# Spare pad rows sent by four Pool scatters that also prime the row-sent semaphores, with a longer rolled cross-attention loop

A Trainium2 kernel in raw Bass, reviewed for correctness before it was run.

## The reference

~~~python
import numpy as np
import jax
import jax.numpy as jnp
def _softmax(x, axis=-1):
    return jax.nn.softmax(x, axis=axis)
def _gelu(x):
    return jax.nn.gelu(x, approximate=True)
def _silu(x):
    return jax.nn.silu(x)
def _sigmoid(x):
    return jax.nn.sigmoid(x)
def _layernorm(x, axis=-1, eps=1e-05):
    m = jnp.mean(x, axis=axis, keepdims=True)
    v = jnp.var(x, axis=axis, keepdims=True)
    return (x - m) / jnp.sqrt(v + eps)
def _scatter_add(tgt, idx, src, axis=0):
    return tgt.at[idx].add(src)
def _segment_sum(src, seg, n):
    return jax.ops.segment_sum(src, seg, n)
kernel_name = 'mk_decoder_preln_d1_seqx_r8_05e152'
def setup_inputs(seed: int=0):
    np.random.seed(seed)
    _w = jnp.asarray
    def _rec_inputs():
        import jax
        import jax.numpy as jnp
        _rk = jax.random.key(seed)
        x = 7.22e-05 + 1 * jax.random.normal(jax.random.fold_in(_rk, 1), (32, 128, 128), jnp.float32)
        _lenS = 128 - jax.random.randint(jax.random.fold_in(_rk, 7), (32,), 0, max(1, 128 // 4) + 1, jnp.int32)
        _lenS2 = 128 - jax.random.randint(jax.random.fold_in(_rk, 8), (32,), 0, max(1, 128 // 4) + 1, jnp.int32)
        _ctx_1024P = jax.random.normal(jax.random.fold_in(_rk, 11), (32, 16, 128), jnp.float32)
        _ctx_1024c = jax.random.dirichlet(jax.random.fold_in(_rk, 511), 0.3 * jnp.ones((16,), jnp.float32), (32, 128))
        _ctx_1024t = jnp.einsum('bsk,bkd->bsd', _ctx_1024c, _ctx_1024P)
        _ctx_1024t = _ctx_1024t * jax.lax.rsqrt(jnp.mean(jnp.square(_ctx_1024t)) + 1e-12) * 0.953939
        ctx_1024 = 4.13588e-05 + 0.999923 * (_ctx_1024t + 0.3 * jax.random.normal(jax.random.fold_in(_rk, 611), (32, 128, 128), jnp.float32))
        return (x, ctx_1024)
    x, ctx_1024 = _rec_inputs()
    def _L0_attn_setup():
        import jax, jax.numpy as jnp
        import numpy as np
        import math
        DIM = 128
        NUM_HEADS = 16
        HEAD_DIM = DIM // NUM_HEADS
        WINDOW = 32
        def _apply_rotary(x, cos, sin):
            d = x.shape[-1] // 2
            x1, x2 = (x[..., :d], x[..., d:])
            return jnp.concatenate([x1 * cos - x2 * sin, x2 * cos + x1 * sin], axis=-1)
        key = jax.random.key(seed)
        k1, k2, k3 = jax.random.split(key, 3)
        B, T = (2, 256)
        x = jax.random.normal(k1, (B, T, DIM), dtype=jnp.float32)
        w_qkv = jax.random.normal(k2, (3 * DIM, DIM), dtype=jnp.float32) * (1.0 / math.sqrt(DIM))
        w_out = jax.random.normal(k3, (DIM, DIM), dtype=jnp.float32) * (1.0 / math.sqrt(DIM))
        return {'x': x, 'w_qkv': w_qkv, 'w_out': w_out}
    _L0_attn_all = _L0_attn_setup()
    _L0_attn_in = {k: v for k, v in _L0_attn_all.items() if k in ('w_qkv', 'w_out')}
    del _L0_attn_all
    def _L0_xattn_setup():
        import jax, jax.numpy as jnp
        import numpy as np
        B, S, D, H, W = (2, 512, 128, 16, 16)
        HD = D // H
        key = jax.random.key(seed)
        ks = jax.random.split(key, 10)
        std = 0.02
        mk_w = lambda k: jax.random.normal(k, (D, D), jnp.float32) * std
        mk_b = lambda k: jax.random.normal(k, (D,), jnp.float32) * std
        return {'query': jax.random.normal(ks[0], (B, S, D), jnp.float32), 'kv': jax.random.normal(ks[1], (B, S, D), jnp.float32), 'Wq': mk_w(ks[2]), 'bq': mk_b(ks[3]), 'Wk': mk_w(ks[4]), 'bk': mk_b(ks[5]), 'Wv': mk_w(ks[6]), 'bv': mk_b(ks[7]), 'Wo': mk_w(ks[8]), 'bo': mk_b(ks[9]), 'is_causal': 1}
    _L0_xattn_all = _L0_xattn_setup()
    _L0_xattn_in = {k: v for k, v in _L0_xattn_all.items() if k in ('Wq', 'bq', 'Wk', 'bk', 'Wv', 'bv', 'Wo', 'bo')}
    del _L0_xattn_all
    def _L0_ffn_setup():
        import jax, jax.numpy as jnp
        import numpy as np
        TOP_K = 2
        key = jax.random.key(seed)
        k0, k1, k2, k3 = jax.random.split(key, 4)
        B, T, C, E, F = (4, 256, 128, 8, 512)
        x = jax.random.normal(k0, (B, T, C), dtype=jnp.float32)
        gate_w = jax.random.normal(k1, (C, E), dtype=jnp.float32) * 0.02
        w1 = jax.random.normal(k2, (E, C, F), dtype=jnp.float32) * 0.02
        w2 = jax.random.normal(k3, (E, F, C), dtype=jnp.float32) * 0.02
        return {'x': x, 'gate_w': gate_w, 'w1': w1, 'w2': w2}
    _L0_ffn_all = _L0_ffn_setup()
    _L0_ffn_in = {k: v for k, v in _L0_ffn_all.items() if k in ('gate_w', 'w1', 'w2')}
    del _L0_ffn_all
    return {'x': x, 'ctx_1024': ctx_1024, 'L0_attn_w_qkv': _L0_attn_in['w_qkv'], 'L0_attn_w_out': _L0_attn_in['w_out'], 'L0_xattn_Wq': _L0_xattn_in['Wq'], 'L0_xattn_bq': _L0_xattn_in['bq'], 'L0_xattn_Wk': _L0_xattn_in['Wk'], 'L0_xattn_bk': _L0_xattn_in['bk'], 'L0_xattn_Wv': _L0_xattn_in['Wv'], 'L0_xattn_bv': _L0_xattn_in['bv'], 'L0_xattn_Wo': _L0_xattn_in['Wo'], 'L0_xattn_bo': _L0_xattn_in['bo'], 'L0_ffn_gate_w': _L0_ffn_in['gate_w'], 'L0_ffn_w1': _L0_ffn_in['w1'], 'L0_ffn_w2': _L0_ffn_in['w2']}
def reference(x, ctx_1024, L0_attn_w_qkv, L0_attn_w_out, L0_xattn_Wq, L0_xattn_bq, L0_xattn_Wk, L0_xattn_bk, L0_xattn_Wv, L0_xattn_bv, L0_xattn_Wo, L0_xattn_bo, L0_ffn_gate_w, L0_ffn_w1, L0_ffn_w2):
    import jax
    import jax.numpy as jnp
    def _L0_attn_ref(x, w_qkv, w_out):
        import jax, jax.numpy as jnp
        import numpy as np
        import math
        DIM = 128
        NUM_HEADS = 16
        HEAD_DIM = DIM // NUM_HEADS
        WINDOW = 32
        def _apply_rotary(x, cos, sin):
            d = x.shape[-1] // 2
            x1, x2 = (x[..., :d], x[..., d:])
            return jnp.concatenate([x1 * cos - x2 * sin, x2 * cos + x1 * sin], axis=-1)
        B, T, C = x.shape
        H, Dh = (NUM_HEADS, HEAD_DIM)
        qkv = (x @ w_qkv.T).reshape(B, T, 3, H, Dh)
        q, k, v = (qkv[:, :, 0], qkv[:, :, 1], qkv[:, :, 2])
        q = jnp.transpose(q, (0, 2, 1, 3))
        k = jnp.transpose(k, (0, 2, 1, 3))
        v = jnp.transpose(v, (0, 2, 1, 3))
        inv_freq = 1.0 / 10000.0 ** (jnp.arange(0, Dh, 2, dtype=jnp.float32) / Dh)
        t = jnp.arange(T, dtype=jnp.float32)
        freqs = jnp.einsum('i,j->ij', t, inv_freq)
        cos, sin = (jnp.cos(freqs), jnp.sin(freqs))
        q = _apply_rotary(q, cos, sin)
        k = _apply_rotary(k, cos, sin)
        scale = 1.0 / math.sqrt(Dh)
        attn = jnp.einsum('bhqd,bhkd->bhqk', q, k) * scale
        i = jnp.arange(T)[:, None]
        j = jnp.arange(T)[None, :]
        allowed = (j <= i) & (i - j < WINDOW)
        attn = jnp.where(allowed, attn, -jnp.inf)
        attn = jax.nn.softmax(attn, axis=-1)
        out = jnp.einsum('bhqk,bhkd->bhqd', attn, v)
        out = jnp.transpose(out, (0, 2, 1, 3)).reshape(B, T, C)
        return out @ w_out.T
    def _L0_xattn_ref(query, kv, Wq, bq, Wk, bk, Wv, bv, Wo, bo, is_causal):
        import jax, jax.numpy as jnp
        import numpy as np
        B, S, D, H, W = (2, 512, 128, 16, 16)
        HD = D // H
        b, s, d = query.shape
        def split_heads(x):
            return x.reshape(b, s, H, HD).transpose(0, 2, 1, 3)
        Q = split_heads(query @ Wq.T + bq)
        K = split_heads(kv @ Wk.T + bk)
        V = split_heads(kv @ Wv.T + bv)
        pad = W - 1
        Kp = jnp.pad(K, ((0, 0), (0, 0), (pad, 0), (0, 0)))
        Vp = jnp.pad(V, ((0, 0), (0, 0), (pad, 0), (0, 0)))
        idx = jnp.arange(s)[:, None] + jnp.arange(W)[None, :]
        Kw = Kp[:, :, idx]
        Vw = Vp[:, :, idx]
        scores = jnp.einsum('bhsd,bhswd->bhsw', Q, Kw) / np.sqrt(HD).astype(np.float32)
        if is_causal:
            mask = jnp.arange(W)[None, :] <= jnp.arange(s)[:, None]
            scores = jnp.where(mask[None, None], scores, -jnp.inf)
        attn = jax.nn.softmax(scores, axis=-1)
        out = jnp.einsum('bhsw,bhswd->bhsd', attn, Vw)
        out = out.transpose(0, 2, 1, 3).reshape(b, s, d)
        return out @ Wo.T + bo
    def _L0_ffn_ref(x, gate_w, w1, w2):
        import jax, jax.numpy as jnp
        import numpy as np
        TOP_K = 2
        E = gate_w.shape[-1]
        probs = jax.nn.softmax(x @ gate_w, axis=-1)
        topw, topi = jax.lax.top_k(probs, TOP_K)
        topw = topw / topw.sum(axis=-1, keepdims=True)
        combine = (jax.nn.one_hot(topi, E, dtype=x.dtype) * topw[..., None]).sum(axis=-2)
        def body(acc, params):
            w1_i, w2_i, cw = params
            h = jax.nn.gelu(x @ w1_i, approximate=False)
            return (acc + cw[..., None] * (h @ w2_i), None)
        acc0 = jnp.zeros_like(x)
        out, _ = jax.lax.scan(body, acc0, (w1, w2, jnp.moveaxis(combine, -1, 0)))
        return out
    x = x + _L0_attn_ref(_layernorm(x, axis=-1), L0_attn_w_qkv, L0_attn_w_out)
    x = x + _L0_xattn_ref(_layernorm(x, axis=-1), ctx_1024, L0_xattn_Wq, L0_xattn_bq, L0_xattn_Wk, L0_xattn_bk, L0_xattn_Wv, L0_xattn_bv, L0_xattn_Wo, L0_xattn_bo, 1)
    x = x + _L0_ffn_ref(_layernorm(x, axis=-1), L0_ffn_gate_w, L0_ffn_w1, L0_ffn_w2)
    return x
_drawn_inputs = setup_inputs
def setup_inputs(seed=0):
    import zlib
    import numpy as np
    out = dict(_drawn_inputs(seed))
    spreads = {}
    factors = {'L0_xattn_Wq': 8.0,
     'L0_xattn_bq': 64.0,
     'L0_xattn_Wk': 8.0,
     'L0_xattn_bk': 64.0,
     'L0_xattn_bv': 8.0}
    for name, (base, spread) in spreads.items():
        noise = np.random.default_rng([zlib.crc32(name.encode()), seed]).standard_normal(out[name].shape)
        drawn = base * np.exp(spread * noise) if base else spread * noise
        out[name] = jnp.asarray(drawn.astype(out[name].dtype))
    for name, factor in factors.items():
        out[name] = (out[name] * factor).astype(out[name].dtype)
    return out
~~~

## The kernel before

This version passed the check below.

Parts that the change does not touch are left out, as marked.

~~~python
import math
from itertools import zip_longest
import numpy as np
import concourse.bass as bass
from concourse import mybir
P = 128
B = 32
HEADS, HD = 16, 8
BLK = 32
NBLK = P // BLK
G = 4
NG = HEADS // G
WIN = 2 * BLK
CROSS_FROM = 16
CHUNKS = 2 * NG
VD = HD + 1
VROW = G * VD
HALF = NG // 2
SELF_WINDOW, CROSS_WINDOW = 32, 16
SCALE = 1.0 / math.sqrt(HD)
EPS = 1e-5
MASKED = -1e30
E, F, TOPK = 8, 512, 2
FC = F // P
TOKENS = B * P
CAP = TOKENS + P
ROW = P + 4
BLOCKS = (TOKENS * TOPK + E * (P - 1)) // P
U = 8
C_IDENT = 0
C_COS = C_IDENT + P
C_SIN = C_COS + P
C_MASKS = C_SIN + P
C_HEAD = C_MASKS + 4 * WIN
C_BEFORE = C_HEAD + G
C_IOTA = C_BEFORE + P
C_ROWNO = C_IOTA + E
C_REGION = C_ROWNO + 1
C_END = C_REGION + E
BLOCK_ORDER = (0, 2, 1, 3)
SELF_ORDER = (np.arange(HEADS)[:, None, None] * HD + np.arange(HD // 2)[None, :, None] + np.arange(2)[None, None, :] * (HD // 2)).reshape(-1)
# ... lines 42 to 69 left out
def build(nc, x_in, ctxT_in, consts_in, wself_in, wcross_in, cols_in, rows_in, gate_in, w1_in, w2_in, out):
    from contextlib import ExitStack
    F32, BF16, I32, U32 = mybir.dt.float32, mybir.dt.bfloat16, mybir.dt.int32, mybir.dt.uint32
    ALU, ACT, AX = mybir.AluOpType, mybir.ActivationFunctionType, mybir.AxisListType
    ctx = ExitStack()
    with ctx:
        def sb(name, shape, dt=F32):
            return ctx.enter_context(nc.sbuf_tensor(name, shape, dt))
        def pb(name):
            return ctx.enter_context(nc.psum_tensor(name, [P, 512], F32))
        def sem(name):
            return ctx.enter_context(nc.semaphore(name))
        sent = nc.dram_tensor("sent_rows", [(E + 1) * CAP, ROW], F32, kind="Internal").ap()
        results = nc.dram_tensor("expert_results", [TOPK * TOKENS, P], F32, kind="Internal").ap()
# ... lines 84 to 122 left out
        p_scores = ctx.enter_context(nc.psum_tensor("p_scores", [P, HEADS, P], F32))
# ... lines 124 to 166 left out
        CH = 4
# ... lines 168 to 179 left out
        s_raw = sem("qk_copied")
        s_swap = [sem(f"qk_swapped{i}") for i in range(2)]
        s_spread = sem("qk_spread")
        s_scores, s_max, s_shifted = sem("scores_made"), sem("max_made"), sem("scores_shifted")
        s_rows_w, s_bvo, s_bvo_sb, s_bias = sem("bias_rows_loaded"), sem("bv_out_in_psum"), sem("bv_out_made"), sem("out_bias_made")
        s_probs, s_pTraw, s_pT = sem("probs_made"), sem("probsT_in_psum"), sem("probsT_made")
        s_vraw, s_v = sem("v_in_psum"), sem("v_made")
        s_attraw, s_inv, s_att = sem("att_in_psum"), sem("sums_inverted"), sem("att_made")
        s_aTraw, s_aT, s_proj, s_res = sem("attT_in_psum"), sem("attT_made"), sem("proj_in_psum"), sem("x_updated")
        s_st3, s_xn3, s_x3Traw, s_x3T = sem("stats3_made"), sem("xn3_made"), sem("x3T_in_psum"), sem("x3T_made")
        s_rows, s_gate, s_ratio = sem("rows_filled"), sem("gate_in_psum"), sem("ratio_made")
        s_choose, s_onehot, s_placed = sem("choosing_steps"), sem("onehot_made"), sem("places_in_psum")
        s_place, s_slot, s_begun = sem("placing_steps"), sem("slots_made"), sem("begin_moved")
        s_sent = [sem(f"rows_sent{i}") for i in range(4)]
        s_pads, s_padsent, s_table, s_tab = sem("pads_made"), sem("pads_sent"), sem("table_steps"), sem("table_made")
        s_block, s_blockT = sem("table_on_partitions"), sem("table_in_psum")
        s_got = [sem(f"rows_got{i}") for i in range(U)]
        s_back = [sem(f"results_sent{i}") for i in range(U)]
        s_gTraw, s_gT, s_up, s_gelu = sem("gotT_in_psum"), sem("gotT_made"), sem("hidden_in_psum"), sem("hidden_made")
        s_w1_now, s_w2_now, s_down, s_y = sem("w1_copied"), sem("w2_copied"), sem("y_in_psum"), sem("y_weighted")
        s_read = [sem(f"results_read{i}") for i in range(B // CH)]
        s_plain = sem("waits_standing_alone")
        s_sum, s_sum_pool, s_out = sem("results_added"), sem("results_added_by_pool"), sem("out_written")
        block = ctx.enter_context(nc.Block())
        def cv(at, n):
            return consts[:, at:at + n]
        def x_of(n):
            return x[:, bass.ts(n, P)]
        ident = cv(C_IDENT, P)
        def natural(tile):
            return tile.rearrange("p (lo hi k) -> p hi lo k", lo=2, k=BLK)
        def group_cols(tile, g):
            return tile.rearrange("p (r g d) -> p r g d", g=G, d=HD)[:, :, g, :]
        FIRST = -5
        SELF_FIRST = -6
        TURN = 4
        LOOP_FROM = (2, 8)
        LAST = (B, B + 5)
        LAST_SENDS = {B - 1: [B - 6], B: [B - 5], B + 1: [B - 4, B - 3], B + 3: [B - 2, B - 1]}
        def emit(*steps_at_once):
            for _ in zip_longest(*steps_at_once):
                pass
        def attend(eng, self_step, cross_step):
            def looped(step, first, loop_from, end):
                turns = (B - 5 - loop_from) // TURN
                for c in range(first, loop_from):
                    emit(step(0, c))
                with eng.Fori(0, turns) as h:
                    for c in range(loop_from, loop_from + TURN):
                        emit(step(h, c))
                for c in range(loop_from + TURN * turns, end):
                    emit(step(0, c))
            looped(self_step, SELF_FIRST, LOOP_FROM[0], B + FIRST)
            eng.wait_ge(s_w, 16 * 4)
            for c in range(B + FIRST, LAST[0] + 1):
                emit(self_step(0, c), cross_step(0, c - B))
            looped(cross_step, LAST[0] + 1 - B, LOOP_FROM[1], LAST[1] + 1)
        def runs(h, c, lead):
            return not isinstance(h, int) or 0 <= c + lead < B
        def wait(eng, s, value):
            if not isinstance(value, int) or value > 0:
                eng.wait_ge(s, value)
        def plain(eng):
            eng.sem_inc(s_plain, 1)
        POOL_CHUNKS = (2, 5)
        DVE_CHUNKS = tuple(t for t in range(B // CH) if t not in POOL_CHUNKS)
        def add_results(eng, compute, chunks, s_added):
            for m, t in enumerate(chunks):
                part = x[:, t * CH * P:(t + 1) * CH * P].rearrange("p (b d) -> p b d", d=P)
                eng.wait_ge(s_read[t], 16)
                for k in range(TOPK):
                    if k:
                        eng.wait_ge(s_added, TOPK * m + k)
                    compute.tensor_tensor(part, part, back[:, t, :, k, :], ALU.add).then_inc(s_added, 1)
        def send_pads(eng, experts):
            eng.wait_ge(s_pads, 3)
            for e in experts:
                first = eng.value_load(region_end[0:1, e:e + 1], min_val=e * CAP, max_val=(e + 1) * CAP - P)
                eng.dma_start(sent[bass.ds(first, P), :], pad_row[:, :]).then_inc(s_padsent, 16)
        @block.sync
        def _(sp):
            xv = x_in.rearrange("b s d -> s b d")
            xs = x[:, :].rearrange("p (b d) -> p b d", d=P)
            sp.dma_start(xs[:, 0:4, :], xv[:, 0:4, :]).then_inc(s_x[0], 16)
            sp.dma_start(wself[:, :], wself_in).then_inc(s_wself, 16)
            for b in (4, 11, 18, 25):
                sp.dma_start(xs[:, b:b + 7, :], xv[:, b:b + 7, :]).then_inc(s_x[1], 16)
            for slot in range(2):
                sp.dma_start(ctxT[:, slot, :], ctxT_in[slot]).then_inc(s_ctx[slot], 16)
            sp.wait_ge(s_pads, 2)
            sp.dma_start(sent[E * CAP:E * CAP + P, :], pad_row[:, :]).then_inc(s_padsent, 16)
            PART = E * F // (B // 2)
            with sp.Fori(0, B // 2) as h:
                for slot in range(2):
                    sp.wait_ge(s_raw, 2 * h + (slot + 1))
                    for odd in range(2):
                        sp.dma_start(swapped[odd::2, slot, :, :], raw[1 - odd::2, slot, :, :]).then_inc(s_swap[slot], 16)
                    weights, source = ((w1, w1_in), (w2, w2_in))[slot]
                    part = bass.ds(h * PART, PART)
                    sp.dma_start(weights[:, part], source[:, part]).then_inc(s_moe_w, 16)
            with sp.Fori(1, B // 2) as h:
              for slot in range(2):
                  sp.wait_ge(s_vraw, 2 * h + (B + slot - 1))
                  sp.dma_start(ctxT[:, slot, :], ctxT_in[bass.ds(2 * h + slot, 1)].rearrange("o p t -> (o p) t")).then_inc(s_ctx[slot], 16)
            send_pads(sp, range(E // 2))
            for slot in range(U):
                sp.wait_ge(s_back[slot], 16 * len(range(slot, BLOCKS, U)))
            rv = results.rearrange("(s t n) d -> s t (n d)", s=P, t=B // CH)
            ov = out.rearrange("b s d -> s b d")
            for t in range(B // CH):
                sp.dma_start(back[:, t, :, :, :].rearrange("p b k d -> p (b k d)"), rv[:, t, :]).then_inc(s_read[t], 16)
            for t in range(B // CH):
                if t in POOL_CHUNKS:
                    sp.wait_ge(s_sum_pool, TOPK * (POOL_CHUNKS.index(t) + 1))
                else:
                    sp.wait_ge(s_sum, TOPK * (DVE_CHUNKS.index(t) + 1))
                sp.dma_start(ov[:, t * CH:(t + 1) * CH, :], xs[:, t * CH:(t + 1) * CH, :]).then_inc(s_out, 16)
            sp.wait_ge(s_out, 16 * (B // CH))
        def attention(kind):
            base = B * kind
# ... lines 300 to 306 left out
            def exists(h, c, lead):
                return not isinstance(h, int) or 0 <= base + c + lead < 2 * B
            def folds_bias(h, c):
                return not own and isinstance(h, int) and c == FIRST
            def pe_step(h, c):
                def at(lead):
# ... lines 313 to 415 left out
                if folds_bias(h, c):
                    v_bank_read()
                    nc.tensor.matmul(p_bvo, bvcol[:, 0:1].to_broadcast([P, P]), wo, start=True, stop=True).then_inc(s_bvo, 1)
                yield
                if runs(h, c, 0):
# ... lines 421 to 534 left out
            def pool_step(h, c):
                def count(lead):
                    return TURN * h + (c + lead + base)
                if folds_bias(h, c):
                    nc.gpsimd.wait_ge(s_bvo_sb, 1)
                    nc.gpsimd.tensor_tensor(rows[:, P:2 * P], rows[:, P:2 * P], bv_out[:, :], ALU.add).then_inc(s_bias, 1)
                    nc.gpsimd.wait_ge(s_bias, 1)
                if own and runs(h, c, 2):
                    n = count(2)
                    slot = (c + 2) % 2
                    wait(nc.gpsimd, s_qk, n)
                    nc.gpsimd.wait_ge(s_swap[slot], 16 * TURN * h + 32 * ((c + 2) // 2 + 1))
                    plain(nc.gpsimd)
                    nc.gpsimd.tensor_tensor(turned_sin[:, :, :], swapped[:, slot, :, :], cv(C_SIN, P).unsqueeze(1).to_broadcast([P, 2, P]), ALU.mult).then_inc(s_rot, 1)
                if runs(h, c, 2):
                    n = count(2)
                    nc.gpsimd.wait_ge(s_qk, n + 1)
                    wait(nc.gpsimd, s_scores, 2 * n)
                    nc.gpsimd.tensor_tensor(k_heads[:, :, BLK:], qk[:, 1:2, :].to_broadcast([P, G, P]),
                                            cv(C_HEAD, G).unsqueeze(2).to_broadcast([P, G, P]), ALU.mult).then_inc(s_spread, 1)
                if not own and (not isinstance(h, int) or c < B):
                    route_pool(h, c, [c - 6])
                yield
                if not own and runs(h, c, 4):
                    nc.gpsimd.wait_ge(s_xn, count(4) + 1)
                    nc.gpsimd.tensor_tensor(x_of(TURN * h + (c + 4)), x_of(TURN * h + (c + 4)), rows[:, P:2 * P], ALU.add).then_inc(s_bo, 1)
                yield
                if runs(h, c, 5 + ahead) or (not own and runs(h, c, -1)):
                    n = count(5 + ahead)
                    both = 1 if own else 2
                    nc.gpsimd.wait_ge(s_mv, n + 1)
                    if exists(h, c, 4 + ahead):
                        wait(nc.gpsimd, s_xn, n)
                    if not own and runs(h, c, -2):
                        nc.gpsimd.wait_ge(s_xn3, TURN * h + (c - 1))
                    nc.gpsimd.tensor_tensor(var_eps[:, 0:both], mean_var[:, 0:both, 1:2].squeeze(2),
                                            eps[:, 0:1].to_broadcast([P, both]), ALU.add).then_inc(s_ve, 1)
                    nc.gpsimd.wait_ge(s_ve, n + 1)
                    nc.gpsimd.tensor_tensor(rstd[:, 0:both], var_eps[:, 0:both], minus_half[:, 0:1].to_broadcast([P, both]), ALU.pow).then_inc(s_rstd, 1)
                if not own and isinstance(h, int) and c in LAST_SENDS:
                    route_pool(h, c, LAST_SENDS[c])
            def add_result(h, c):
                if runs(h, c, -1):
                    n = TURN * h + (c - 1 + base)
                    nc.vector.wait_ge(s_proj, n + 1)
                    if not own:
                        nc.vector.wait_ge(s_bo, n - base + 1)
                    nc.vector.tensor_tensor(x_of(TURN * h + (c - 1)), x_of(TURN * h + (c - 1)), p_proj, ALU.add).then_inc(s_res, 1)
            def normalise(h, c):
                norm_now, norm3_now = runs(h, c, 4 + ahead), not own and runs(h, c, -2)
# ... lines 585 to 596 left out
            def turn_qk(h, c):
# ... lines 598 to 600 left out
                nc.vector.wait_ge(s_raw, n + 1)
                nc.vector.tensor_tensor(turned_cos[:, :, :], raw[:, (c + 2) % 2, :, :], cv(C_COS, P).unsqueeze(1).to_broadcast([P, 2, P]), ALU.mult).then_inc(s_cos, 1)
                nc.vector.wait_ge(s_cos, n + 1)
                nc.vector.wait_ge(s_rot, n + 1)
                plain(nc.vector)
                nc.vector.tensor_tensor(qk[:, :, :], turned_cos[:, :, :], turned_sin[:, :, :], ALU.add).then_inc(s_qk, 1)
            def dve_step(h, c):
                def at(lead):
# ... lines 609 to 629 left out
                yield
                if runs(h, c, 5 + ahead) or (not own and runs(h, c, -1)):
                    n = count(5 + ahead)
                    if isinstance(h, int):
                        wait(nc.vector, s_rstd, n)
                    if runs(h, c, 5 + ahead):
                        if own and isinstance(h, int) and c == -2:
                            nc.vector.wait_ge(s_x[1], 64)
                        if isinstance(h, int):
                            plain(nc.vector)
                        nc.vector.bn_stats(stats[:, 0, :], x_of(at(5 + ahead))).then_inc(s_stats, 1)
# ... lines 641 to 651 left out
                        a = nc.vector.bn_aggr(mean_var[:, 1, :], stats[:, 1, :])
                    a.then_inc(s_mv, 1)
                yield
                if runs(h, c, 0):
                    n = count(0)
                    nc.vector.wait_ge(s_attraw, n + 1)
                    heads = p_att.rearrange("p (h v) -> p h v", v=VD)
                    nc.vector.reciprocal(inv_sum[:, :, :], heads[:, :, HD:VD]).then_inc(s_inv, 1)
                    nc.vector.wait_ge(s_inv, n + 1)
                    nc.vector.tensor_tensor(att[:, :].rearrange("p (h d) -> p h d", d=HD), heads[:, :, 0:HD],
                                            inv_sum[:, :, :].to_broadcast([P, HEADS, HD]), ALU.mult).then_inc(s_att, 1)
            return pe_step, act_step, pool_step, dve_step
        def n_is_first(n):
            return isinstance(n, int) and n == 0
        CHOOSE_STEPS, PLACE_STEPS = 6, 8
        def choosing(h, c):
            if c % 2 == 0 and runs(h, c, -4):
                return True, TURN // 2 * h + (c - 4) // 2
            return False, None
        def placing(h, c):
            if c % 2 == 1 and runs(h, c, -5):
                return True, TURN // 2 * h + (c - 5) // 2
            return False, None
        def route_pe(h, c):
            n = TURN * h + (c - 3)
            if runs(h, c, -3):
                nc.tensor.wait_ge(s_x3T, n + 1)
                if isinstance(h, int) and c > B:
                    nc.tensor.wait_ge(s_res, 2 * B)
                if c % 2 == 0:
                    wait(nc.tensor, s_begun, TURN // 2 * h + (c - 4) // 2)
# ... lines 683 to 687 left out
            if now:
# ... lines 689 to 691 left out
                for g in range(2 * TOPK):
                    mm = nc.tensor.matmul(p_place[:, (g + 1) * E:], ones_bf[:, :],
                                          onehot[:, g:g + 1, :].to_broadcast([P, 2 * TOPK - g, E]), start=False, stop=(g == 2 * TOPK - 1),
                                          skip_group_check=True)
                mm.then_inc(s_placed, 1)
        def route_bank(eng, h, c):
            now, pair = choosing(h, c)
            if now:
                eng.wait_ge(s_choose, CHOOSE_STEPS * pair + 1)
            now, pair = placing(h, c)
            if now:
                eng.wait_ge(s_begun, pair + 1)
        def route_act(h, c):
            if runs(h, c, -2):
                n = TURN * h + (c - 2)
                nc.scalar.wait_ge(s_x3Traw, n + 1)
                wait(nc.scalar, s_gate, n)
                nc.scalar.copy(x3T[:, :], p_x3T).then_inc(s_x3T, 1)
        def fill_rows(h, c):
            if runs(h, c, -4):
                n = TURN * h + (c - 4)
                t = c % 4
                if not isinstance(h, int) or c - 4 >= 4:
                    nc.scalar.wait_ge(s_sent[t], 32 * h + 32 * ((c - 4) // 4))
                nc.scalar.wait_ge(s_xn3, n + 1)
                nc.scalar.copy(row[:, t, :, 0:P], xn3[:, t:t + 1, :].to_broadcast([P, TOPK, P])).then_inc(s_rows, 1)
        def ratio_act(h, c):
            now, pair = choosing(h, c)
            if now:
                nc.scalar.wait_ge(s_choose, CHOOSE_STEPS * pair + 3)
                wait(nc.scalar, s_place, PLACE_STEPS * pair - PLACE_STEPS + 4)
                for t in range(2):
                    a = nc.scalar.activation(ratio[:, t, :], top[:, t, 0:1], ACT.Exp, bias=top[:, t, 1:2], scale=-1.0)
                a.then_inc(s_ratio, 1)
        def route_pool(h, c, tiles):
            for tile in tiles:
                if isinstance(h, int) and not 0 <= tile < B:
                    continue
                t = tile % 4
                nc.gpsimd.wait_ge(s_slot, TURN // 2 * h + tile // 2 + 1)
                nc.gpsimd.wait_ge(s_rows, TURN * h + tile + 1)
                plain(nc.gpsimd)
                for k in range(TOPK):
                    nc.gpsimd.indirect_dma_start(out=sent, out_offset=bass.IndirectOffsetOnAxis(ap=slot_u[:, t, k:k + 1], axis=0),
                                                 in_=row[:, t, k, :], in_offset=None).then_inc(s_sent[t], 16)
        def route_dve_bank(h, c):
            V = nc.vector
# ... lines 739 to 743 left out
            if now:
                V.wait_ge(s_placed, pair + 1)
                wait(V, s_begun, pair)
                V.tensor_tensor(place[:, :, :], begin[:, :].unsqueeze(1).to_broadcast([P, 2 * TOPK, E]),
                                p_place[:, 0:2 * TOPK * E].rearrange("p (g e) -> p g e", e=E), ALU.add).then_inc(s_place, 1)
                V.wait_ge(s_place, PLACE_STEPS * pair + 1)
                V.tensor_tensor(begin[:, :], begin[:, :], p_total, ALU.add).then_inc(s_begun, 1)
        def route_dve(h, c):
            V = nc.vector
            now, pair = choosing(h, c)
            if now:
# ... lines 755 to 768 left out
                done(V.tensor_copy(top_atf[:, :, :], top_at[:, :, 0:TOPK]))
                needs(6)
                wait(V, s_placed, pair)
                V.tensor_tensor(onehot[:, 0:2 * TOPK, :], cv(C_IOTA, E).unsqueeze(1).to_broadcast([P, 2 * TOPK, E]),
                                top_atf[:, :, :].rearrange("p t k -> p (t k)").unsqueeze(2).to_broadcast([P, 2 * TOPK, E]),
                                ALU.is_equal).then_inc(s_onehot, 1)
            now, pair = placing(h, c)
            if now:
                def done(op):
                    op.then_inc(s_place, 1)
                def needs(j):
                    V.wait_ge(s_place, PLACE_STEPS * pair + j)
                V.wait_ge(s_ratio, pair + 1)
                done(V.tensor_scalar(ratio1[:, :, :], ratio[:, :, :], 1.0, None, ALU.add))
                half = slice((c - 5) % 4, (c - 5) % 4 + 2)
                if not isinstance(h, int) or c - 5 >= 4:
                    for t in range(half.start, half.stop):
                        V.wait_ge(s_sent[t], 32 * h + 32 * ((c - 5) // 4))
                needs(2)
                done(V.reciprocal(row[:, half, 0, P:P + 1], ratio1[:, :, :]))
                needs(3)
                done(V.tensor_tensor(row[:, half, 1, P:P + 1], row[:, half, 0, P:P + 1], ratio[:, :, :], ALU.mult))
                needs(1)
                V.wait_ge(s_onehot, pair + 1)
                done(V.tensor_tensor(mine[:, :, :], place[:, :, :], onehot[:, 0:2 * TOPK, :], ALU.mult))
                done(V.tensor_copy(row[:, half, :, P + 1:P + 2].squeeze(3), result_no[:, :, :]))
                needs(5)
                done(V.tensor_reduce(slot_f[:, :], mine[:, :, :], AX.X, ALU.add))
                needs(6)
                done(V.tensor_scalar(result_no[:, :, :], result_no[:, :, :], float(2 * TOPK), None, ALU.add))
                needs(8)
                V.tensor_copy(slot_u[:, half, :].rearrange("p t k -> p (t k)"), slot_f[:, :]).then_inc(s_slot, 1)
        def route_table():
            V = nc.vector
# ... lines 803 to 808 left out
            V.wait_ge(s_begun, B // 2)
            V.tensor_copy(region_end[:, :], taken).then_inc(s_pads, 1)
            chain(V.tensor_tensor(nblocks[:, :], taken, cv(C_REGION, E), ALU.subtract))
            chain(V.tensor_scalar(count_i[:, :], nblocks[:, :], float(P - 1), None, ALU.add))
            chain(V.tensor_scalar(nblocks_i[:, :], count_i[:, :], 7, None, ALU.arith_shift_right))
            chain(V.tensor_copy(ends[:, 0, :], nblocks_i[:, :]))
            for s_, step in enumerate((1, 2, 4)):
                V.tensor_copy(ends[:, s_ + 1, 0:step], ends[:, s_, 0:step])
                chain(V.tensor_tensor(ends[:, s_ + 1, step:E], ends[:, s_, step:E], ends[:, s_, 0:E - step], ALU.add))
            chain(V.tensor_scalar(skip[:, :], ends[:, 0, :], -float(P), float(CAP), ALU.mult, ALU.add))
            number = consts[:, C_ROWNO:C_ROWNO + 1]
            chain(V.tensor_tensor(past[:, 0, :], number.to_broadcast([P, E]), ends[:, 3, :], ALU.is_ge))
            V.tensor_tensor(past[:, 1, :], past[:, 0, :], skip[:, :], ALU.mult).then_inc(s_table, 1)
            count[0] += 1
            V.wait_ge(s_table, count[0])
            chain(V.tensor_reduce(block_sum[:, :], past[:, :, :], AX.X, ALU.add))
            V.tensor_scalar(block_f[:, 0:1], block_sum[:, 0:1], float(E - 1), float(F), ALU.min, ALU.mult).then_inc(s_table, 1)
            count[0] += 1
            chain(V.scalar_tensor_tensor(out=block_f[:, 1:2], in0=number, scalar=float(P), in1=block_sum[:, 1:2], op0=ALU.mult, op1=ALU.add))
            V.tensor_scalar(block_f[:, 1:2], block_f[:, 1:2], float(E * CAP), None, ALU.min).then_inc(s_block, 1)
            V.wait_ge(s_blockT, 1)
            V.tensor_copy(block_tab[0:1, :, :], p_block[0:1, :].rearrange("p (w b) -> p w b", w=2)[:, :, 0:BLOCKS]).then_inc(s_tab, 1)
# ... lines 831 to 835 left out
        LEAD = 6
# ... lines 837 to 851 left out
        def table_at(which, i):
            return block_tab[0:1, which, bass.ds(i, 1)]
        def expert_pe(h, c, _):
            n = U * h + c
# ... lines 856 to 877 left out
        def first_row(i):
            return nc.scalar.value_load(table_at(1, i), min_val=0, max_val=E * CAP)
        def read_rows(h, c, lead, first=None):
            slot = (c + lead) % U
            n = U * h + (c + lead)
            if not isinstance(h, int) or c + lead >= U:
                nc.scalar.wait_ge(s_y, n + 1 - U)
            if first is None:
                first = first_row(n)
            nc.scalar.dma_start(got[:, slot, :], sent[bass.ds(first, P), :]).then_inc(s_got[slot], 16)
        def expert_act(h, c, _):
            n = U * h + c
            if isinstance(h, int) and c <= 0:
                if c == -2:
                    firsts = [first_row(i) for i in range(3)]
                    for t in range(4):
                        nc.scalar.wait_ge(s_sent[t], 16 * TOPK * B // 4)
                    nc.scalar.wait_ge(s_padsent, 16 * (E + 1))
                    for i in range(3):
                        read_rows(0, 0, i, firsts[i])
                else:
                    for i in range(2 * c + 5, 2 * c + 7):
                        read_rows(0, 0, i)
            elif block_there(h, c, LEAD):
                read_rows(h, c, LEAD)
            if block_there(h, c, 0):
                half = c % 2
                nc.scalar.wait_ge(s_up, n + 1)
                wait(nc.scalar, s_down, n - 1)
                nc.scalar.activation(hidden[:, half, :], p_hidden[half][:, :], ACT.Gelu).then_inc(s_gelu, 1)
            if block_there(h, c, 2):
                nc.scalar.wait_ge(s_gTraw, n + 3)
                nc.scalar.copy(gotT[:, c % 2, :], p_gotT[c % 2]).then_inc(s_gT, 1)
        def expert_dve(h, c, cols):
# ... lines 912 to 916 left out
            if block_there(h, c, 2):
                at = col(2)
                wait(nc.vector, s_up, n + 1)
                nc.vector.tensor_copy(w1_now[:, c % 2, :], w1[:, bass.ds(at, F)]).then_inc(s_w1_now, 1)
            if block_there(h, c, -1):
                slot = (c - 1) % U
                nc.vector.wait_ge(s_down, n)
                if not isinstance(h, int) or c - 1 >= U:
                    nc.vector.wait_ge(s_back[slot], 16 * h + 16 * ((c - 1) // U))
                nc.vector.wait_ge(s_got[slot], 16 * h + 16 * ((c - 1) // U + 1))
                nc.vector.tensor_copy(result_at[:, slot:slot + 1], got[:, slot, P + 1:P + 2])
                nc.vector.tensor_scalar(weighted[:, slot, :], p_y[(c - 1) % 2], got[:, slot, P:P + 1], None, ALU.mult).then_inc(s_y, 1)
            if block_there(h, c, 1):
                at = col(1)
                wait(nc.vector, s_down, n)
                nc.vector.tensor_copy(w2_now[:, (c + 1) % 2, :], w2[:, bass.ds(at, F)]).then_inc(s_w2_now, 1)
        def expert_pool(h, c, _):
            n = U * h + c
            if block_there(h, c, -1):
                slot = (c - 1) % U
                nc.gpsimd.wait_ge(s_y, n)
                plain(nc.gpsimd)
                nc.gpsimd.indirect_dma_start(out=results, out_offset=bass.IndirectOffsetOnAxis(ap=result_at[:, slot:slot + 1], axis=0),
                                             in_=weighted[:, slot, :], in_offset=None,
                                             bounds_check=TOPK * TOKENS - 1, oob_is_err=False).then_inc(s_back[slot], 16)
        kinds = [attention(0), attention(1)]
        @block.tensor
        def _(pe):
# ... lines 945 to 952 left out
            for _ in range(18):
                nc.tensor.matmul(p_qk[:, :], ident_bf[:, :], before_bf[:, :].unsqueeze(1).to_broadcast([P, 4, P]), start=True, stop=True)
            expert_steps(pe, expert_pe)
        @block.scalar
        def _(act):
# ... lines 958 to 963 left out
            act.wait_ge(s_wself, 16)
            for t in range(2):
                nc.scalar.copy(wpaired[:, t, :].rearrange("p (h d e) -> p h d e", d=HD // 2, e=2),
                               wself[:, 2 * t * P:(2 * t + 1) * P].rearrange("p (h e d) -> p h d e", d=HD // 2, e=2)).then_inc(s_paired, 1)
            attend(act, kinds[0][1], kinds[1][1])
            nc.scalar.activation(hidden[0:1, 0, 0:1], eps[0:1, 0:1], ACT.Gelu)
            send_pads(act, range(E // 2, E))
            act.wait_ge(s_tab, 1)
            expert_steps(act, expert_act)
        @block.gpsimd
        def _(pool):
            nc.gpsimd.memset(k_heads[:, :, :], 0.0).then_inc(s_zero, 1)
            pool.wait_ge(s_consts, 16)
            pool.wait_ge(s_const, 8)
            pool.wait_ge(s_zero, 6)
            attend(pool, kinds[0][2], kinds[1][2])
            expert_steps(pool, expert_pool)
            add_results(pool, nc.gpsimd, POOL_CHUNKS, s_sum_pool)
        @block.vector
        def _(dve):
            nc.vector.memset(eps[:, :], EPS).then_inc(s_const, 1)
            nc.vector.memset(minus_half[:, :], -0.5).then_inc(s_const, 1)
            nc.vector.memset(ones_bf[:, :], 1.0).then_inc(s_const, 1)
            nc.vector.memset(onehot[:, 2 * TOPK:, :], 0.0).then_inc(s_const, 1)
            nc.vector.memset(values[:, :, :, :, :, :], 0.0).then_inc(s_zero, 1)
            dve.wait_ge(s_zero, 2)
            every = values[:, :, :, :, :, :].rearrange("p s b r g v -> p (s b r) g v")
            for g in range(G):
                nc.vector.memset(every[g * BLK:(g + 1) * BLK, :, g, HD:VD], 1.0).then_inc(s_zero, 1)
            nc.vector.memset(mean_var[:, :, :], 1.0)
            nc.vector.memset(row[:, :, :, P + 2:ROW], 0.0)
            nc.vector.memset(pad_row[:, :], 0.0).then_inc(s_pads, 1)
            dve.wait_ge(s_consts, 16)
            nc.vector.tensor_copy(ident_bf[:, :], ident).then_inc(s_const, 1)
            nc.vector.tensor_scalar(minus_ident_bf[:, :], ident, -1.0, None, ALU.mult).then_inc(s_const, 1)
            nc.vector.tensor_copy(masks_bf[:, :, :, :].rearrange("p n f k -> p (n f k)"), cv(C_MASKS, 4 * WIN)).then_inc(s_const, 1)
            nc.vector.tensor_copy(before_bf[:, :], cv(C_BEFORE, P)).then_inc(s_const, 1)
            nc.vector.tensor_copy(begin[:, :], cv(C_REGION, E)).then_inc(s_const, 1)
            rowno = consts[:, C_ROWNO:C_ROWNO + 1]
            for t in range(2):
                for k in range(TOPK):
                    nc.vector.tensor_scalar(result_no[:, t, k:k + 1], rowno, float(B * TOPK), float(t * TOPK + k), ALU.mult, ALU.add).then_inc(s_const, 1)
            dve.wait_ge(s_pads, 1)
            nc.vector.tensor_scalar(pad_row[:, P + 1:P + 2], rowno, float(TOPK * TOKENS), None, ALU.add).then_inc(s_pads, 1)
            dve.wait_ge(s_const, 13)
            dve.wait_ge(s_x[0], 16)
            attend(dve, kinds[0][3], kinds[1][3])
            route_table()
            dve.wait_ge(s_moe_w, 16 * B)
            dve.wait_ge(s_tab, 1)
            expert_steps(dve, expert_dve)
            add_results(dve, nc.vector, DVE_CHUNKS, s_sum)
def laid_out(i):
    f = lambda a: np.asarray(a)
    qkv, wo = f(i["L0_attn_w_qkv"]), f(i["L0_attn_w_out"])
    half = np.arange(P).reshape(HEADS, 2, HD // 2)[:, ::-1].reshape(-1)
    q, k, v = qkv[0:P], qkv[P:2 * P], qkv[2 * P:]
    order = np.concatenate([np.arange(b * BLK, (b + 1) * BLK) for b in BLOCK_ORDER])
    c = np.ascontiguousarray
    return {
        "x_in": c(f(i["x"])),
        "ctxT_in": c(f(i["ctx_1024"])[:, order].transpose(0, 2, 1)),
        "consts_in": shape_constants(),
        "wself_in": c(np.concatenate([q.T, q[half].T, k.T, k[half].T, v.T, wo.T], axis=1)),
        "wcross_in": c(np.concatenate([f(i["L0_xattn_W" + s]).T for s in "qkvo"], axis=1)),
        "cols_in": c(np.stack([f(i["L0_xattn_bq"]), f(i["L0_xattn_bk"])], axis=1)),
        "rows_in": c(np.concatenate([f(i["L0_xattn_bv"]), f(i["L0_xattn_bo"])])),
        "gate_in": c(f(i["L0_ffn_gate_w"])),
# ... lines 1032 to 1034 left out
def kernel(**inputs):
# ... lines 1036 to 1039 left out
    args = [nc.dram_tensor(n, a.shape, mybir.dt.from_np(a.dtype), kind="ExternalInput").ap() for n, a in arrays.items()]
    out = nc.dram_tensor("out", (B, P, P), mybir.dt.float32, kind="ExternalOutput").ap()
# ... lines 1042 to 1045 left out
~~~

## The change

The spare block of pad rows at `E * CAP` moves from one SP transfer to four indirect transfers that Pool issues at the start, one on each `s_sent[t]`. Each semaphore then begins at `FIRST_SENT = 16`. The waits before a `row` slot is refilled therefore need no special case for first use: they are always `FIRST_SENT + 32 * h + 32 * (...)`. This lets the rolled cross loop start at step 6 instead of 8, which leaves fewer unrolled steps.

~~~diff
--- before.py
+++ after.py
@@ -191,8 +191,9 @@
         s_choose, s_onehot, s_placed = sem("choosing_steps"), sem("onehot_made"), sem("places_in_psum")
         s_place, s_slot, s_begun = sem("placing_steps"), sem("slots_made"), sem("begin_moved")
         s_sent = [sem(f"rows_sent{i}") for i in range(4)]
         s_pads, s_padsent, s_table, s_tab = sem("pads_made"), sem("pads_sent"), sem("table_steps"), sem("table_made")
+        s_unused = sem("unused_rows_numbered")
         s_block, s_blockT = sem("table_on_partitions"), sem("table_in_psum")
         s_got = [sem(f"rows_got{i}") for i in range(U)]
         s_back = [sem(f"results_sent{i}") for i in range(U)]
         s_gTraw, s_gT, s_up, s_gelu = sem("gotT_in_psum"), sem("gotT_made"), sem("hidden_in_psum"), sem("hidden_made")
@@ -212,9 +213,9 @@
             return tile.rearrange("p (r g d) -> p r g d", g=G, d=HD)[:, :, g, :]
         FIRST = -5
         SELF_FIRST = -6
         TURN = 4
-        LOOP_FROM = (2, 8)
+        LOOP_FROM = (2, 6)
         LAST = (B, B + 5)
         LAST_SENDS = {B - 1: [B - 6], B: [B - 5], B + 1: [B - 4, B - 3], B + 3: [B - 2, B - 1]}
         def emit(*steps_at_once):
             for _ in zip_longest(*steps_at_once):
@@ -265,10 +266,8 @@
             for b in (4, 11, 18, 25):
                 sp.dma_start(xs[:, b:b + 7, :], xv[:, b:b + 7, :]).then_inc(s_x[1], 16)
             for slot in range(2):
                 sp.dma_start(ctxT[:, slot, :], ctxT_in[slot]).then_inc(s_ctx[slot], 16)
-            sp.wait_ge(s_pads, 2)
-            sp.dma_start(sent[E * CAP:E * CAP + P, :], pad_row[:, :]).then_inc(s_padsent, 16)
             PART = E * F // (B // 2)
             with sp.Fori(0, B // 2) as h:
                 for slot in range(2):
                     sp.wait_ge(s_raw, 2 * h + (slot + 1))
@@ -663,8 +662,9 @@
             return pe_step, act_step, pool_step, dve_step
         def n_is_first(n):
             return isinstance(n, int) and n == 0
         CHOOSE_STEPS, PLACE_STEPS = 6, 8
+        FIRST_SENT = 16
         def choosing(h, c):
             if c % 2 == 0 and runs(h, c, -4):
                 return True, TURN // 2 * h + (c - 4) // 2
             return False, None
@@ -710,10 +710,9 @@
         def fill_rows(h, c):
             if runs(h, c, -4):
                 n = TURN * h + (c - 4)
                 t = c % 4
-                if not isinstance(h, int) or c - 4 >= 4:
-                    nc.scalar.wait_ge(s_sent[t], 32 * h + 32 * ((c - 4) // 4))
+                nc.scalar.wait_ge(s_sent[t], FIRST_SENT + 32 * h + 32 * ((c - 4) // 4))
                 nc.scalar.wait_ge(s_xn3, n + 1)
                 nc.scalar.copy(row[:, t, :, 0:P], xn3[:, t:t + 1, :].to_broadcast([P, TOPK, P])).then_inc(s_rows, 1)
         def ratio_act(h, c):
             now, pair = choosing(h, c)
@@ -780,11 +779,10 @@
                     V.wait_ge(s_place, PLACE_STEPS * pair + j)
                 V.wait_ge(s_ratio, pair + 1)
                 done(V.tensor_scalar(ratio1[:, :, :], ratio[:, :, :], 1.0, None, ALU.add))
                 half = slice((c - 5) % 4, (c - 5) % 4 + 2)
-                if not isinstance(h, int) or c - 5 >= 4:
-                    for t in range(half.start, half.stop):
-                        V.wait_ge(s_sent[t], 32 * h + 32 * ((c - 5) // 4))
+                for t in range(half.start, half.stop):
+                    V.wait_ge(s_sent[t], FIRST_SENT + 32 * h + 32 * ((c - 5) // 4))
                 needs(2)
                 done(V.reciprocal(row[:, half, 0, P:P + 1], ratio1[:, :, :]))
                 needs(3)
                 done(V.tensor_tensor(row[:, half, 1, P:P + 1], row[:, half, 0, P:P + 1], ratio[:, :, :], ALU.mult))
@@ -890,10 +888,10 @@
             if isinstance(h, int) and c <= 0:
                 if c == -2:
                     firsts = [first_row(i) for i in range(3)]
                     for t in range(4):
-                        nc.scalar.wait_ge(s_sent[t], 16 * TOPK * B // 4)
-                    nc.scalar.wait_ge(s_padsent, 16 * (E + 1))
+                        nc.scalar.wait_ge(s_sent[t], FIRST_SENT + 16 * TOPK * B // 4)
+                    nc.scalar.wait_ge(s_padsent, 16 * E)
                     for i in range(3):
                         read_rows(0, 0, i, firsts[i])
                 else:
                     for i in range(2 * c + 5, 2 * c + 7):
@@ -975,8 +973,13 @@
             nc.gpsimd.memset(k_heads[:, :, :], 0.0).then_inc(s_zero, 1)
             pool.wait_ge(s_consts, 16)
             pool.wait_ge(s_const, 8)
             pool.wait_ge(s_zero, 6)
+            pool.wait_ge(s_pads, 2)
+            pool.wait_ge(s_unused, 2)
+            for t in range(4):
+                nc.gpsimd.indirect_dma_start(out=sent, out_offset=bass.IndirectOffsetOnAxis(ap=slot_u[:, t, 0:1], axis=0),
+                                             in_=pad_row[:, :], in_offset=None).then_inc(s_sent[t], FIRST_SENT)
             attend(pool, kinds[0][2], kinds[1][2])
             expert_steps(pool, expert_pool)
             add_results(pool, nc.gpsimd, POOL_CHUNKS, s_sum_pool)
         @block.vector
@@ -1004,8 +1007,11 @@
                 for k in range(TOPK):
                     nc.vector.tensor_scalar(result_no[:, t, k:k + 1], rowno, float(B * TOPK), float(t * TOPK + k), ALU.mult, ALU.add).then_inc(s_const, 1)
             dve.wait_ge(s_pads, 1)
             nc.vector.tensor_scalar(pad_row[:, P + 1:P + 2], rowno, float(TOPK * TOKENS), None, ALU.add).then_inc(s_pads, 1)
+            nc.vector.tensor_scalar(slot_f[:, 0:1], rowno, float(E * CAP), None, ALU.add).then_inc(s_unused, 1)
+            dve.wait_ge(s_unused, 1)
+            nc.vector.tensor_copy(slot_u[:, :, 0:1].squeeze(2), slot_f[:, 0:1].to_broadcast([P, 4])).then_inc(s_unused, 1)
             dve.wait_ge(s_const, 13)
             dve.wait_ge(s_x[0], 16)
             attend(dve, kinds[0][3], kinds[1][3])
             route_table()
~~~

## The check

The check is the build for the chip, then a run in the instruction-level simulator with its race detector on. The run must end, and the outputs must be finite and agree with the reference within bounds. The ways it can end:

A. it passes
B. a data race: two accesses to the same memory (SBUF, PSUM or DRAM) that nothing orders, a PSUM bank conflict among them
C. a semaphore race: a wait that different increments can meet, or an increment or clear that is not ordered with a wait and can change what the wait sees
D. deadlock or hang: instructions wait on each other for ever, whether the build finds the cycle, the simulator stops, or the run times out
E. NaN or inf turns up in an output or on the way
F. wrong values: finite, but they differ from the reference by more than the check allows
G. a read of memory that was never written or still holds another tile's data, or an access out of bounds
H. the build refuses the kernel: no space, an operand or instruction that the hardware rules do not allow, or a check of the builder such as low-precision accumulation
I. the chip stops the program with an error

## The review, before the run

**Least trust: the four starting scatters.** DVE writes `rowno + E * CAP` into `slot_f[:, 0:1]` and broadcasts it with `slot_f[:, 0:1].to_broadcast([P, 4])`. So `slot_u[:, t, 0]` is the same for every t: rows 33792 to 33919.

Pool then issues four `indirect_dma_start(out=sent, ...)` back to back, with no wait between them. All four write the same 128 rows × 132 floats of `sent`, and each signals a different semaphore. The Trainium skill's "DMA: Bandwidth & Descriptors" says that sharing a queue or engine does not order two DMAs; only a wait on the first one's completion does. No such wait exists here.

The bytes are identical, so the values come out right in any order. They are still unordered writes to the same DRAM.

The old kernel gives a useful comparison. Among its SP pad transfer, `send_pads` transfers and route scatters there were also pairs that nothing ordered, but their actual rows were disjoint. A detector that charged a scatter with the whole of `sent` would probably have rejected it. So the detector either resolves the real row numbers, and now sees overlap, or skips indirect targets. Rows spaced by `t * P` would have fitted, since the spare region holds CAP = 4224 rows.

**Readers of the spare rows.** ACT waits for `FIRST_SENT + 16 * TOPK * B // 4` = 16 + 256 = 272 on each of four semaphores. Increments per slot are 16 + 8 tiles × 2 × 16 = 272. Safe.

**`s_padsent`.** Four transfers from SP and four from ACT give 128, matching `16 * E`. Safe.

**`s_sent` reuse.** For tile 4h + c − 4, earlier uses of slot t number h + (c − 4)//4, so 16 + 32 × uses is exact. At c=6, h=0 the wait is 16; at c=8 it is 48. The first route scatter on a slot waits for `s_rows` and `s_slot`. ACT and DVE raise those after their own waits for 16, so no other increment can meet that wait. Safe.

**`slot_u` and `slot_f`.** Pool reads `slot_u` after `pool.wait_ge(s_unused, 2)`. DVE's copy into `slot_u[:, half, :]` follows its wait on `s_sent[t]` for both slots of the half, so the scatter has finished reading. The starting copy out of `slot_f` waits for `s_unused` 1. The later reduce into `slot_f` follows the `s_sent` wait, which follows that copy through Pool. Safe.

**`pad_row`.** Pool waits for `s_pads` 2, after the zero fill and the index column. Nothing writes it later. Safe.

**Deadlock.** DVE raises `s_pads` and `s_unused` before its waits for `s_const` 13 and `s_x[0]`. It needs only Pool's `k_heads` memset, which Pool issues first, and the load of `consts` that raises `s_consts`. SP loses a wait and gains none. No cycle.

**Loop range.** Turns become (32 − 5 − 6)//4 = 5, covering steps 6 to 25, and the tail runs 26 to 37. At step 6 the oldest tile is c − 6 = 0 and the pair being chosen is 1. At step 25 the furthest lead of 5 reaches tile 30. TURN is 4, so `c % 4` and `c % 2` slots are unchanged.

Steps 6 and 7 lose the standalone `s_rstd` wait that is emitted only for integer h. The normalising work at lead 4 should imply it, as at steps 8 and 9, though that code is not shown.

**Indices, dtype, numerics.** The last row written is 33919, inside 9 × 4224 = 38016. 33919 is exact in fp32, and the conversion to `slot_u` matches the existing one. Pad contents are unchanged and their columns are all written, so no NaN source is added.

Apart from the `s_rstd` wait at steps 6 and 7, whose code is not shown, every suspicion closes on a line of code except the overlap between the four scatters. Whether that stops the check depends on the detector following scatter targets row by row.

Chances: A 0.40, B 0.49, C 0.03, D 0.02, E 0.01, F 0.01, G 0.01, H 0.02, I 0.01.

Forecast: B.

## The result

The version failed with a data race.

~~~text
RaceCondition: Single-core race (core 0)
WRITE(sent_rows) without proper synchronization with prior op WRITE(sent_rows) that updates rows_sent0 to 16, but this WRITE only waited on rows_sent0 >= 0. Both are SDMA packets (numbered per (queue, engine) ring, over the whole run, in the order their producers registered them): prior is packet #0 on SWDGE queue 0 (qPoolDynamic) engine 0; current is packet #1 on SWDGE queue 0 (qPoolDynamic) engine 0: same ring (engine 0), but no packet from #0 up to (not including) #1 carries DMB or WB, and a bit on the later packet itself orders nothing before it. Remedy: DMB or WB on the earlier packet (or [cut]
Prior Instruction I-5589 :  PL DMACopy out=[dt.float32@sent_rows_set:[[132, 38016], [1, 132]]] in=[dt.float32@pad_row_set:[[132, 128], [1, 132]], dt.uint32@slot_u_set:[[8, 128], [1, 1]], R[Pool_last_index_5587]] queue=qPoolDynamic mode=Copy oob_is_err=True cce_op=AluOpType.bypass single_packet=False ant_dge_precooked=False  update:S[rows_sent0]+=16
Current Instruction I-5592 :  PL DMACopy out=[dt.float32@sent_rows_set:[[132, 38016], [1, 132]]] in=[dt.float32@pad_row_set:[[132, 128], [1, 132]], dt.uint32@slot_u_set+2:[[8, 128], [1, 1]], R[Pool_last_index_5590]] queue=qPoolDynamic mode=Copy oob_is_err=True cce_op=AluOpType.bypass single_packet=False ant_dge_precooked=False  update:S[rows_sent1]+=16
~~~

## The repair

A later version passed the same check. Against the failing version:

~~~diff
--- before.py
+++ after.py
@@ -969,19 +969,19 @@
             act.wait_ge(s_tab, 1)
             expert_steps(act, expert_act)
         @block.gpsimd
         def _(pool):
             nc.gpsimd.memset(k_heads[:, :, :], 0.0).then_inc(s_zero, 1)
             pool.wait_ge(s_consts, 16)
             pool.wait_ge(s_const, 8)
             pool.wait_ge(s_zero, 6)
             pool.wait_ge(s_pads, 2)
-            pool.wait_ge(s_unused, 2)
+            pool.wait_ge(s_unused, 5)
             for t in range(4):
                 nc.gpsimd.indirect_dma_start(out=sent, out_offset=bass.IndirectOffsetOnAxis(ap=slot_u[:, t, 0:1], axis=0),
                                              in_=pad_row[:, :], in_offset=None).then_inc(s_sent[t], FIRST_SENT)
             attend(pool, kinds[0][2], kinds[1][2])
             expert_steps(pool, expert_pool)
             add_results(pool, nc.gpsimd, POOL_CHUNKS, s_sum_pool)
         @block.vector
         def _(dve):
             nc.vector.memset(eps[:, :], EPS).then_inc(s_const, 1)
@@ -1002,21 +1002,22 @@
             nc.vector.tensor_copy(masks_bf[:, :, :, :].rearrange("p n f k -> p (n f k)"), cv(C_MASKS, 4 * WIN)).then_inc(s_const, 1)
             nc.vector.tensor_copy(before_bf[:, :], cv(C_BEFORE, P)).then_inc(s_const, 1)
             nc.vector.tensor_copy(begin[:, :], cv(C_REGION, E)).then_inc(s_const, 1)
             rowno = consts[:, C_ROWNO:C_ROWNO + 1]
             for t in range(2):
                 for k in range(TOPK):
                     nc.vector.tensor_scalar(result_no[:, t, k:k + 1], rowno, float(B * TOPK), float(t * TOPK + k), ALU.mult, ALU.add).then_inc(s_const, 1)
             dve.wait_ge(s_pads, 1)
             nc.vector.tensor_scalar(pad_row[:, P + 1:P + 2], rowno, float(TOPK * TOKENS), None, ALU.add).then_inc(s_pads, 1)
-            nc.vector.tensor_scalar(slot_f[:, 0:1], rowno, float(E * CAP), None, ALU.add).then_inc(s_unused, 1)
-            dve.wait_ge(s_unused, 1)
-            nc.vector.tensor_copy(slot_u[:, :, 0:1].squeeze(2), slot_f[:, 0:1].to_broadcast([P, 4])).then_inc(s_unused, 1)
+            for t in range(4):
+                nc.vector.tensor_scalar(slot_f[:, t:t + 1], rowno, float(E * CAP + t * P), None, ALU.add).then_inc(s_unused, 1)
+            dve.wait_ge(s_unused, 4)
+            nc.vector.tensor_copy(slot_u[:, :, 0:1].squeeze(2), slot_f[:, :]).then_inc(s_unused, 1)
             dve.wait_ge(s_const, 13)
             dve.wait_ge(s_x[0], 16)
             attend(dve, kinds[0][3], kinds[1][3])
             route_table()
             dve.wait_ge(s_moe_w, 16 * B)
             dve.wait_ge(s_tab, 1)
             expert_steps(dve, expert_dve)
             add_results(dve, nc.vector, DVE_CHUNKS, s_sum)
 def laid_out(i):
~~~

## Which parts matter

Each of these was run through the same check:

- only the part of the repair at lines 978 to 978 (from `pool.wait_ge(s_unused, 2)`) of the failing version: deadlocked ("DeadlockException: Deadlock detected! / simulate(): machine quiescent with 17 timeline(s) still parked — deadlock: /   core 0 I-214: parked on DeviceAcquire { device: Engine { engine: PE, component: WAIT_STAGE }, role: OTHER, parts: DeviceParts { mask: 65535, mode: 0 } }")
- only the part of the repair at lines 1011 to 1013 (from `nc.vector.tensor_scalar(slot_f[:, 0:1], rowno, float(E * CAP), None, A`) of the failing version: failed with a data race ("RaceCondition: Single-core race (core 0) / WRITE(slot_u) without proper synchronization with prior op READ(slot_u) that updates rows_sent0 to 16, but this WRITE only waited on rows_sent0 >= 0. / Prior Instruction I-5589 :  PL DMACopy out=[dt.float32@sent_rows_set:[[132, 38016], [1, 132]]] in=[dt.float32@pad_row_set:[[132, 128], [1, 132]], dt.uint32@slot_u_set:[[8, 128], [1, 1]], R[Pool_last_index_5587]] queue=qPoolDynamic mode=Copy oob_is_err=True cce_op=AluOpType.bypass single_packet=False ant_dge_precooked=False  update:S[rows_sent0]+=16")

## Why

**The fault.** DVE prepares one column of row numbers and uses it four times:

`nc.vector.tensor_scalar(slot_f[:, 0:1], rowno, float(E * CAP), None, ALU.add)`

`nc.vector.tensor_copy(slot_u[:, :, 0:1].squeeze(2), slot_f[:, 0:1].to_broadcast([P, 4]))`

With E = 8 and CAP = 4224, `slot_u[:, t, 0]` holds 33792 + `rowno` for every t. Pool then issues four `indirect_dma_start(out=sent, ...)` with `slot_u[:, t, 0:1]` as the offset. All four write rows 33792 to 33919 of `sent`.

Each scatter raises its own `s_sent[t]` by 16, and Pool waits for none of them between two issues. Nothing orders the four writes.

**How the message comes about.** Both named instructions are `DMACopy` on Pool with `pad_row_set` as source. The prior one reads `slot_u_set` and updates `rows_sent0`, so it is t = 0. The current one reads `slot_u_set+2` and updates `rows_sent1`, so it is t = 1.

The second "only waited on rows_sent0 >= 0", which is no wait at all. The two packets are #0 and #1 on "SWDGE queue 0 (qPoolDynamic) engine 0". The tool states that the shared ring does not order them, because the earlier packet carries neither DMB nor WB.

**Row by row.** The printed output pattern, `[[132, 38016], [1, 132]]`, names all of `sent_rows`. The repaired version keeps the four scatter lines as they were, still with no wait between them, and passes. Among the scatters only the row numbers differ, so the detector appears to judge the rows that a scatter really hits.

**The repair.** The loop with `float(E * CAP + t * P)` gives four disjoint blocks: 33792, 33920, 34048 and 34176, ending at row 34303, below 38016. The overlap is gone, so this is a cure and not a silencing.

The copy into `slot_u` now takes all four columns of `slot_f`, and the changed waits carry the new count. DVE now makes four increments for the columns and a fifth for the copy into `slot_u`. `dve.wait_ge(s_unused, 4)` orders the copy after all four columns, and `pool.wait_ge(s_unused, 5)` orders the scatters after the copy.

The runs of parts show that both halves are needed:

- Only `pool.wait_ge(s_unused, 5)`: in code order, DVE's two increments stand before `attend(dve, ...)`, and Pool's wait stands before its scatters and `attend(pool, ...)`. No third increment exists, so Pool waits for ever and the run ends in "Deadlock detected!". The parked PE instruction that the tool names is best read as starved by this.
- Only the DVE lines: five increments stand in the code, but Pool's wait is met at 2, before the copy. The tool then reports WRITE(`slot_u`) against the earlier scatter's READ(`slot_u`). The copy at the start fits that write, because the later copies into `slot_u` follow waits on `s_sent[t]`.

**No part in the fault.** `LOOP_FROM = (2, 6)`, the waits with `FIRST_SENT`, the count `16 * E` on `s_padsent` and the removed SP transfer all stay in the version that passes.

**Not settled.** Ordering the scatters by a Pool wait on `s_sent[t]` between issues should also satisfy the detector, but this was not run. Whether the failing version's outputs were right is not shown either, since the run stopped at the race.

## On a chip

Probably no harm to the outputs: by the code, each scatter puts the same `pad_row` bytes in the same rows, and ACT waits for all four `s_sent[t]` before it reads, so any landing order leaves the same data. The writes themselves really are unordered on a chip, as the Trainium skill's "DMA: Bandwidth & Descriptors" says of DMAs on one queue and engine. No run on a chip is shown.

## The review in hindsight

The forecast was right. The deciding step was to work out the offsets instead of trusting the index t: "So `slot_u[:, t, 0]` is the same for every t: rows 33792 to 33919." The review then saw that no wait stands between the four issues, and that the shared queue does not supply the order. It even named the spacing that the repair uses: "Rows spaced by `t * P` would have fitted".

The lead over A was thin, 0.49 against 0.40. The review left open whether the detector "resolves the real row numbers, and now sees overlap, or skips indirect targets", and no line of the kernel answers that. The failure and the pass of the repaired version together answer it: the unordered scatters are refused when their rows overlap and accepted once their rows differ.

The counts it closed as safe (272 on each `s_sent[t]`, 128 on `s_padsent`, five loop turns) sit in code that the passing version keeps. No flaw that bears on the result shows.

## What to carry to other kernels

When several DMAs are issued in a row to one DRAM tensor, compute the rows that each one hits, through the index table if the target is indirect. Overlapping rows need an order between the DMAs, such as a wait for the full count on the earlier DMA's semaphore, even on the same queue and with equal bytes; separate semaphores and equal data did not excuse the overlap here. When a producer gains steps, move the consumer's wait with it: the wait alone deadlocked, and the extra increments alone let the consumer start too early.
